# A change to a kernel

A Trainium2 kernel in raw Bass. Each change is traced through the code before it is run; then its result is given, and at the end why.

## The inputs

From the reference program:

~~~python
kernel_name = 'mk_flamingo_gated_d2_seqx_r8_1b9f37'
~~~

The reference program's inputs, by name, type and shape:

~~~text
x: float32 [16, 128, 256]
ctx_1024: float32 [16, 128, 128]
mask_BxS2_bf1: bool [16, 128]
g_xattn: float32 [2]
g_ffn: float32 [2]
L0_xattn_Wq: float32 [256, 2048]
L0_xattn_Wk: float32 [128, 2048]
L0_xattn_Wv: float32 [128, 2048]
L0_xattn_Wo: float32 [2048, 256]
L0_xattn_gq: float32 [128]
L0_xattn_gk: float32 [128]
L0_ffn_gate_W_packed: int32 [2048, 128]
L0_ffn_gate_scales: float32 [2048, 8]
L0_ffn_up_W_packed: int32 [2048, 128]
L0_ffn_up_scales: float32 [2048, 8]
L0_ffn_down_W_packed: int32 [256, 1024]
L0_ffn_down_scales: float32 [256, 64]
L1_xattn_Wq: float32 [256, 2048]
L1_xattn_Wk: float32 [128, 1024]
L1_xattn_Wv: float32 [128, 1024]
L1_xattn_Wo: float32 [2048, 256]
L1_ffn_W_router: float32 [8, 256]
L1_ffn_W_sgate: float32 [1, 256]
L1_ffn_Ws_gate_up: float32 [256, 1408]
L1_ffn_Ws_down: float32 [704, 256]
L1_ffn_We_gate_up: float32 [8, 256, 352]
L1_ffn_We_down: float32 [8, 176, 256]
~~~

## The kernel

This version passes the check below. Parts that the changes do not touch are left out, as marked.

~~~python
from contextlib import ExitStack
import concourse.bass as bass
from concourse import mybir
F32 = mybir.dt.float32
F32R = mybir.dt.float32r
I32 = mybir.dt.int32
U8 = mybir.dt.uint8
F8 = mybir.dt.float8e3
ALU = mybir.AluOpType
ACT = mybir.ActivationFunctionType
AX = mybir.AxisListType
P = 128
B = 16
D = 256
KD = D // P
H = 16
GB = 4
G = B // GB
N = GB * P
QH = 4
NQ = H // QH
# ... lines 22 to 24 left out
I_SH, I_MOE, E = 704, 176, 8
NF0 = 2048
NF1 = I_SH + E * I_MOE
def f32(ap):
    return ap.bitcast(F32)
class Core:
    def __init__(self, nc, ctx):
        self.nc, self.ctx = nc, ctx
        self.x = self.sb("x_sb", [P, B, D])
        self.ident = self.sb("ident", [P, P])
# ... lines 35 to 37 left out
        self.bank = [ctx.enter_context(nc.psum_tensor(f"bank{i}", [P, N], F32)) for i in range(8)]
        self.sems = []
    def sem(self, name):
        self.sems.append(self.nc.alloc_semaphore(name))
        return self.sems[-1]
    def recycle_semaphores(self):
        self.nc.clear_and_free_semaphores(self.sems)
        self.sems = []
# ... lines 46 to 51 stand in the diff
    return nc.tensor.matmul(out, w[1], x[0], start=False, stop=stop)
def moments(nc, dve, m, bn, mv, sem):
# ... lines 54 to 60 left out
    nc.vector.scalar_tensor_tensor(out=mv[:, 5, :], in0=mv[:, 3, :], scalar=0.25, in1=mv[:, 3, :], op0=ALU.mult, op1=ALU.mult)
    nc.vector.tensor_scalar(mv[:, 6, :], mv[:, 4, :], 1.0 / D, EPS, ALU.mult, ALU.add).then_inc(sem("halves_ready"), 1)
# ... lines 63 to 69 stand in the diff
    kv = H if layer == 0 else SKV
    rep = H // kv
    nq_t = 0 if layer == 0 else KD * H // 4
    nk_t = 0 if layer == 0 else kv // 4
    nv_t = kv // 4
    with ExitStack() as ctx:
        def sb(name, shape, dt=F32):
            return ctx.enter_context(nc.sbuf_tensor(f"{name}_p{layer}", shape, dt))
        def sem(name):
            return core.sem(f"{name}_p{layer}")
# ... lines 80 to 85 left out
        filled, hi_done, raw_hi, drained = sem("bank_filled"), sem("hi_done"), sem("raw_hi_done"), sem("bank_drained")
        if layer == 1:
# ... lines 88 to 90 left out
            loaded_c, loaded_m, zeroed = sem("loaded_c"), sem("loaded_m"), sem("zeroed")
        else:
            small = sb("small", [P, 6])
            loaded_s, loaded_x, zeroed, ident_made, made = (sem(n) for n in ("loaded_s", "loaded_x", "zeroed", "ident_made", "made"))
# ... lines 95 to 99 left out
        with nc.Block() as block:
            @block.sync
            def _(sp):
                if layer == 0:
                    sp.dma_start(small[:, 0:2], a["g_xattn"].partition_broadcast(P)).then_inc(loaded_s, 16)
# ... lines 105 to 123 left out
                def _(pool):
                    nc.gpsimd.memset(core.ident[:, :], 0.0).then_inc(zeroed, 1)
                    nc.gpsimd.memset(core.half[:, :], -0.5).then_inc(made, 1)
                    nc.gpsimd.memset(core.ones[:, :], 1.0).then_inc(made, 1)
                    pool.wait_ge(zeroed, 1)
                    nc.gpsimd.affine_select(out=core.ident[:, :], in_=core.ident[:, :], compare_op=ALU.not_equal,
                                            fill=1.0, base=0, pattern=[[-1, P]], channel_multiplier=1).then_inc(ident_made, 1)
                    pool.wait_ge(made, 2)
# ... lines 132 to 198 left out
            def _(dve):
# ... lines 200 to 212 left out
                for n, (kind, i) in enumerate(units):
# ... lines 214 to 222 left out
                    nc.vector.tensor_tensor(target(kind, i, 1), bank_view(n, kind), f32(target(kind, i, 0)),
                                            ALU.subtract).then_inc(drained, 1)
def quad_order(layer, j):
# ... lines 226 to 232 left out
    order = []
    for word in text.split():
# ... lines 235 to 240 left out
RING = ("X", "CT", "K", "Q", "KT", "SSQ", "E")
DRAINED = {"Kc": "K", "Qc": "Q", "KTc": "KT"}
def orders_of(layer):
# ... lines 244 to 255 left out
    start += [s for s in quad_order(layer, NQ) if s[0] not in ("W", "OUT", "E")]
    body = [s for j in range(1, NQ + 1) for s in quad_order(layer, j)]
    last = [s for j in range(1, NQ) for s in quad_order(layer, j)
# ... lines 259 to 266 stand in the diff
        def pair(name, shape):
            return [sb(f"{name}_{p}", shape, F32R) for p in ("hi", "lo")]
        sems = {}
        def sem(name):
            if name not in sems:
                sems[name] = core.sem(f"{name}_a{L}")
            return sems[name]
        q = sb("q", [P, 2, QH, N])
        probs = sb("probs", [P, 2, QH, P])
        pt = pair("pt", [P, QH * P])
        pc = pair("pc", [P, 2, GB, QH, P])
        xt = pair("xt", [P, KD, N])
# ... lines 279 to 284 stand in the diff
        nmax = sb("nmax", [P, 2, QH])
        nbias = sb("nbias", [P, 2, QH])
        den = sb("den", [P, 2, QH])
# ... lines 288 to 294 stand in the diff
            ct = pair("ct", [P, GB, P])
            k_ss = sb("k_ss", [P, GB * QH])
            k_r = sb("k_r", [P, GB * QH])
# ... lines 298 to 304 stand in the diff
        root = float(P) ** -0.5
        def quads(g, j):
            return g * NQ + j
        def nth(per, m, i):
            return m * per + (i + 1)
        def round_of(name, g, j):
            if name in PROJ:
                return quads(g, j + 1)
            if name in NEXT:
                return g + 1
            if name in ("OUT", "E"):
                return g
            return quads(g, j)
        per = {"X": 2, "CT": 2, "K": 4, "Q": 4, "KT": 4, "SSQ": 4, "E": 2}
        filled = {n: sem(f"{n.lower()}_filled") for n in per}
        released = {"X": sem("x_split"), "CT": sem("ct_split"), "K": sem("k_copied"), "Q": sem("q_copied"), "KT": sem("kt_copied"),
                    "SSQ": sem("ssq_copied"), "E": sem("x_updated")}
        orders = orders_of(L)
        rings = {}
        for part, order in orders.items():
            ring = [s for s in order if s[0] in RING]
# ... lines 326 to 336 left out
        with nc.Block() as block:
            @block.sync
            def _(sp):
                def load(g):
# ... lines 341 to 346 stand in the diff
            @block.tensor
            def _(pe):
                def bank_free(part, g, step):
                    ring, slots = rings[part]
                    at = ring.index(step)
                    if at < 2 and part == "start":
                        return proj_bank[slots[step]]
                    before, gb = (ring, g) if at >= 2 else (rings["body"][0], g - 1)
                    n, i, j = before[at - 2]
                    pe.wait_ge(released[n], nth(per[n], round_of(n, gb, j), i))
                    return proj_bank[slots[step]]
                def step(part, g, name, i, j):
# ... lines 359 to 371 left out
                    elif name == "K":
                        if i % 2 == 0:
                            pe.wait_ge(sem("ct_split"), nth(2, g + (j + 1) // NQ, i // 2))
                        t = (j + 1) % NQ
                        cols = slice(t * QH * P, (t + 1) * QH * P)
                        last = three_pass(nc, bank[:, :], [c[:, i, :] for c in ct], [k[:, cols] for k in w["k"]], True, True)
                    elif name == "Q":
                        if i == 0:
                            pe.wait_ge(sem("x_split"), nth(2, g + (j + 1) // NQ, 1))
# ... lines 381 to 418 left out
                        pe.wait_ge(sem("pc_ready"), m * 4 + i + credit("pc_ready"))
# ... lines 420 to 424 left out
                            pe.wait_ge(sem("pc_ready"), nth(4, m - 1, GB - 1) + credit("pc_ready"))
                        if i == 0 and j == 1:
                            pe.wait_ge(sem("out_read"), 2 * g + credit("out_read"))
# ... lines 428 to 435 left out
                            pe.wait_ge(sem("out_read"), 2 * g + 2 + credit("out_read"))
# ... lines 437 to 465 left out
                        act.wait_ge(sem("k_summed"), nth(4, m, i) - 2 + credit("k_summed"))
# ... lines 467 to 484 left out
                            nc.scalar.activation(out_sb[:, e, :], out_t[e][:, :], ACT.Copy).then_inc(sem("out_read"), 1)
# ... lines 486 to 493 left out
                act.sem_inc(sem("out_read"), credit("out_read"))
# ... lines 495 to 497 left out
            def _(dve):
                def step(part, g, name, i, j):
# ... lines 500 to 527 left out
                                                ALU.add).then_inc(sem("k_summed"), 1)
                    elif name == "KN":
                        dve.wait_ge(sem("k_summed"), nth(4, m, GB - 1) + credit("k_summed"))
# ... lines 531 to 555 left out
                        nc.vector.tensor_tensor(lo, c_bank[:, :], f32(hi), ALU.subtract).then_inc(sem("pc_ready"), 1)
# ... lines 557 to 565 left out
                    elif name == "E":
                        dve.wait_ge(filled[name], nth(2, m, i))
# ... lines 568 to 570 left out
                for first in ["pc_ready"] + (["k_summed"] if L == 0 else []):
                    dve.sem_inc(sem(first), credit(first))
# ... lines 573 to 575 left out
            def _(pool):
                def step(part, g, name, i, j):
# ... lines 578 to 581 left out
                    elif name == "R":
                        pool.wait_ge(sem("rden_ready"), nth(4, m, i))
# ... lines 584 to 589 left out
                    elif name == "KH":
                        pool.wait_ge(sem("k_copied"), nth(4, m, i))
# ... lines 592 to 594 left out
                    elif name == "SSQ":
                        pool.wait_ge(sem("ssq_copied"), nth(4, m, i))
                        nc.gpsimd.tensor_tensor(q_r[:, (j + 1) % 2, i, :], q_ss[:, i, :], core.half[:, 0:GB], ALU.pow).then_inc(sem("q_norm_ready"), 1)
                step.engine = pool
                walk(step)
def flamingo(nc, a, out):
# ... lines 601 to 606 stand in the diff
                def sb(name, shape, dt=F32):
                    return ctx.enter_context(nc.sbuf_tensor(f"{name}{layer}", shape, dt))
                w = {"q": pair("wq", [P, KD, H * P]), "vo": pair("wvo", [P, H, D])}
# ... lines 610 to 612 left out
                else:
                    w["ctx_t"] = sb("ctx_t", [P, B * P])
                    w["bias"] = sb("bias", [P, B * P], F32R)
                    w["bias_row"] = sb("bias_row", [P, P], F32R)
# ... lines 617 to 624 stand in the diff
    BLOCK = 32
    CODE_BITS = 0xB8 - 256 << 24
    CH = 1024
    chunks = [(m, half) for m in range(3) for half in range(2)]
    with ExitStack() as ctx:
        def sb(name, shape, dt=F32):
            return ctx.enter_context(nc.sbuf_tensor(f"{name}_dq", shape, dt))
        def sem(name):
            return core.sem(f"{name}_dq")
        words = [sb(f"words{m}", [P, 2 * CH], I32) for m in range(3)]
# ... lines 635 to 637 left out
        loaded = [sem(f"loaded{m}") for m in range(3)]
        scaled, shifted, placed, ready, filled, hi_done, drained = (
            sem(n) for n in ("scaled", "shifted", "placed", "ready", "filled", "hi_done", "drained"))
        units = [(c, u) for c in range(len(chunks)) for u in range(4)]
        with nc.Block() as block:
            def target(c, u, part):
                m, half = chunks[c]
                if m < 2:
                    cols = slice((half * 8 + 2 * u) * P, (half * 8 + 2 * u + 2) * P)
                    return targets[m][part][:, :, cols].rearrange("p k (t n) -> p t k n", n=P)
                return targets[2][part][:, 4 * u:4 * u + 4, half * P:(half + 1) * P]
            def view(n):
# ... lines 650 to 653 left out
            def _(sp):
                for m in range(3):
                    sp.dma_start(words[m][:, :], packed[m]).then_inc(loaded[m], 16)
                    sp.dma_start(scale[m][:, :], scales[m]).then_inc(loaded[m], 16)
            @block.gpsimd
            def _(pool):
                for c, (m, half) in enumerate(chunks):
                    if c >= 2:
                        pool.wait_ge(filled, 4 * (c - 1))
                    if half == 0:
                        pool.wait_ge(scaled, m + 1)
                    for nib in range(2):
                        pool.wait_ge(placed, 2 * c + nib + 1)
                        v = value[:, c % 2, :].rearrange("p (b e n) -> p b e n", e=BLOCK // 2, n=2)[:, :, :, nib]
                        quarter = codes[:, c % 2, nib, :].bitcast(F8).rearrange("p (b e n) -> p b e n", e=BLOCK // 2, n=4)[:, :, :, 3]
                        blocks = 2 * CH // BLOCK
                        sc = scale[m][:, half * blocks:(half + 1) * blocks].unsqueeze(2).to_broadcast([P, blocks, BLOCK // 2])
                        nc.gpsimd.tensor_tensor(v, quarter, sc, ALU.mult).then_inc(ready, 1)
            @block.vector
            def _(dve):
                def split(n):
                    c, u = units[n]
                    dve.wait_ge(hi_done, n + 1)
                    nc.vector.tensor_tensor(target(c, u, 1), view(n), f32(target(c, u, 0)), ALU.subtract).then_inc(drained, 1)
                for c, (m, half) in enumerate(chunks):
                    dve.wait_ge(loaded[m], 32)
# ... lines 680 to 683 left out
                    word = words[m][:, half * CH:(half + 1) * CH]
# ... lines 685 to 697 left out
            def _(pe):
                for n, (c, u) in enumerate(units):
                    pe.wait_ge(ready, 2 * c + 2)
                    if n >= 8:
                        pe.wait_ge(drained, n - 7)
                    for a in range(4):
                        t = 4 * u + a
                        last = nc.tensor.transpose(core.bank[n % 8][:, a * P:(a + 1) * P], value[:, c % 2, t * P:(t + 1) * P], core.ident[:, :])
                    last.then_inc(filled, 1)
            @block.scalar
            def _(act):
# ... lines 709 to 801 stand in the diff
    with ExitStack() as ctx:
        def sb(name, shape, dt=F32):
            return ctx.enter_context(nc.sbuf_tensor(f"{name}_f{L}", shape, dt))
        def pair(name, shape):
            return [sb(f"{name}_{p}", shape, F32R) for p in ("hi", "lo")]
        sems = {}
        def sem(name):
            if name not in sems:
                sems[name] = core.sem(f"{name}_f{L}")
# ... lines 811 to 818 stand in the diff
                return v.rearrange("(e p) c -> p e c", p=P)
            names = ("gate", "up", "down")
            packed = [rows(a["L0_ffn_gate_W_packed"]), rows(a["L0_ffn_up_W_packed"]), tiled(a["L0_ffn_down_W_packed"])]
# ... lines 822 to 832 stand in the diff
        hid = sb("hid", [P, 2, N])
        hs = pair("hs", [P, LAG + 1, N])
        out_sb = sb("out_sb", [P, KD, N])
        if L == 1:
# ... lines 837 to 843 left out
            prob, factor = sb("prob", [P, GB, E]), sb("factor", [P, GB, NF])
# ... lines 845 to 864 stand in the diff
        for part, order in orders.items():
            ring = [s for s in order if s[0] in per]
            shift = len(ring) % 2 if part == "start" else 0
            rings[part] = ring, {s: (n + shift) % 2 for n, s in enumerate(ring)}
# ... lines 869 to 890 stand in the diff
            @block.tensor
            def _(pe):
                def bank_free(part, g, step):
# ... lines 894 to 912 stand in the diff
                        for b in range(GB):
                            last = nc.tensor.transpose(bank[:, b * P:(b + 1) * P], xn[:, b, i * P:(i + 1) * P], core.ident[:, :])
# ... lines 915 to 920 stand in the diff
                            for k in range(KD):
                                last = three_pass(nc, banks[i % 2][:, :], [v[:, k, i * P:(i + 1) * P] for v in w[key]],
# ... lines 923 to 936 stand in the diff
                        last.then_inc(sem("down_done"), 1)
# ... lines 938 to 949 stand in the diff
                                              k == 0, k == KD - 1)
                    elif name == "RTT":
                        pe.wait_ge(released["RT"], m + 1)
# ... lines 953 to 957 left out
                            last = nc.tensor.transpose(bank[:, b * P:(b + 1) * P], w["factors"][:, b, :], core.ident[:, :])
                    else:
                        return
                    last.then_inc(filled[name], 1)
                step.engine = pe
# ... lines 963 to 977 stand in the diff
                        if i:
                            split_hi(g, i - 1)
                    elif name == "FLUSH":
                        split_hi(g, NT - 1)
                    elif name == "OUT":
                        act.wait_ge(sem("down_done"), g * NT + NT)
                        for e in range(KD):
                            nc.scalar.activation(out_sb[:, e, :], out_t[e][:, :], ACT.Copy).then_inc(sem("out_read"), 1)
                    elif name == "RT":
                        act.wait_ge(filled["RT"], m + 1)
                        nc.scalar.activation(logit_t[:, :], bank[:, :], ACT.Copy).then_inc(released["RT"], 1)
                    elif name == "RTT":
# ... lines 990 to 1000 stand in the diff
            def _(dve):
                CHAIN = 11
                def router_factors(m, bank):
                    steps = [0]
                    def chained(ins):
                        steps[0] += 1
                        ins.then_inc(sem("router_step"), 1)
                        dve.wait_ge(sem("router_step"), m * CHAIN + steps[0])
                    nc.vector.tensor_copy(logit[:, :, :], bank[:, :].rearrange("p (b r) -> p b r", r=P)[:, :, 0:NF]).then_inc(released["RTT"], 1)
                    dve.wait_ge(released["RTT"], m + 1)
                    chained(nc.vector.tensor_reduce(lmax[:, :], logit[:, :, 1:NF], AX.X, ALU.max))
                    nc.vector.tensor_scalar(shifted[:, :, 0:1], logit[:, :, 0:1], -1.0, None, ALU.mult)
                    nc.vector.tensor_tensor(shifted[:, :, 1:NF], logit[:, :, 1:NF], lmax[:, :].unsqueeze(2).to_broadcast([P, GB, E]),
                                            ALU.subtract).then_inc(sem("shifted_ready"), 1)
# ... lines 1015 to 1024 left out
                    chained(nc.vector.tensor_tensor(ties[:, :, :, :], ties[:, :, :, :], w["tri"][:, :, :].unsqueeze(1).to_broadcast([P, GB, E, E]), ALU.mult))
# ... lines 1026 to 1029 left out
                    assert steps[0] == CHAIN
                    nc.vector.tensor_copy(logit[:, :, :], factor[:, :, :]).then_inc(sem("factor_ready"), 1)
# ... lines 1032 to 1044 stand in the diff
                        moments(nc, dve, m, bn, mv, sem)
                    elif name == "LNB":
                        dve.wait_ge(sem("rstd_ready"), m + 1)
                        for b in range(GB):
                            last = nc.vector.tensor_scalar(xn[:, b, :], flat(core.x[:, bass.ds(m * GB + b, 1), :]), mv[:, 0, b:b + 1],
                                                           rstd[:, b:b + 1], ALU.subtract, ALU.mult)
                        last.then_inc(sem("xn_ready"), 1)
                    elif name == "X":
# ... lines 1053 to 1060 stand in the diff
                            split_lo(g, i - 1)
# ... lines 1062 to 1090 stand in the diff
        "L0_xattn_Wq", "L0_xattn_Wk", "L0_xattn_Wv", "L0_xattn_Wo", "L0_xattn_gq", "L0_xattn_gk",
        "L0_ffn_gate_W_packed", "L0_ffn_gate_scales", "L0_ffn_up_W_packed", "L0_ffn_up_scales",
# ... lines 1093 to 1110 left out
~~~

## The check

Each version is built for the chip and then run in the instruction-level simulator with its race detector on. The run must end, and the outputs must be finite and agree with the reference within bounds. A version can fail by a data race, a semaphore race, a deadlock, NaN or inf, wrong values, a read of memory that it has not written, or a refusal by the build. The simulator fills memory that was never written with NaN and refuses most reads of bytes that still belong to an earlier tile. The race detector takes semaphore waits and drains, with what follows from them, as order. Queue order serves between TensorE's matmuls and transposes, except in the row-tile case below; on another engine it does not order a compute instruction's write after an earlier compute instruction's read, whatever the distance. It also counts as data races, when nothing orders them, two engines on one PSUM bank and 32-partition quadrant, reads included; two matmuls from different row tiles of one tiling mode into one bank and quadrant; and two Pool instructions in which different Q7 cores both read or both write the same 16 partitions, the cores being counted from each operand's start partition. A wait on an engine's compute instruction covers its earlier compute instructions. Most reads of SBUF or PSUM bytes last written under another tensor's name are refused, padding included.

## Change 1, to the kernel above

~~~diff
--- before.py
+++ after.py
@@ -46,6 +46,10 @@
         self.nc.all_engine_barrier()
     def sb(self, name, shape, dt=F32):
         return self.ctx.enter_context(self.nc.sbuf_tensor(name, shape, dt))
+    def two_views(self, name, shape, ctx):
+        offset = (self.nc.sbuf_base + 31) // 32 * 32
+        rounded = ctx.enter_context(self.nc.sbuf_tensor(f"{name}_lo", shape, F32R))
+        return self.nc.alloc_sbuf_tensor_at(f"{name}_raw", shape, F32, offset=offset), rounded
 def three_pass(nc, out, w, x, start, stop):
     nc.tensor.matmul(out, w[0], x[0], start=start, stop=False)
     nc.tensor.matmul(out, w[0], x[1], start=False, stop=False)
@@ -63,7 +67,7 @@
     dve.wait_ge(sem("halves_ready"), m * 2 + 2)
     nc.vector.tensor_tensor(mv[:, 1, :], mv[:, 6, :], mv[:, 5, :], ALU.add).then_inc(sem("moments_ready"), 1)
 def credit(name):
-    return {"k_summed": 2, "E": 1, "pc_ready": 1, "out_read": 1, "h_ready": 1}.get(name, 0)
+    return {"k_summed": 2, "pc_ready": 1, "out_read": 1}.get(name, 0)
 def flat(ap):
     return ap.rearrange("p a b -> p (a b)")
 def prepare_attention(nc, core, layer, Wq, Wk, Wv, Wo, w, a):
@@ -259,8 +263,9 @@
             if s[0] not in NEXT and not (j == NQ - 1 and s[0] in PROJ) and s[2] < NQ]
     last += each(NQ, "W") + [("OUT", 0, NQ), ("E", 0, NQ), ("E", 1, NQ)]
     return {"start": start, "body": body, "last": last}
-def attention(nc, core, layer, w, ctx_dram):
+def attention(nc, core, layer, w, a, gate_up):
     L = layer
+    ctx_dram = a["ctx_1024"]
     with ExitStack() as ctx:
         def sb(name, shape, dt=F32):
             return ctx.enter_context(nc.sbuf_tensor(f"{name}_a{L}", shape, dt))
@@ -279,6 +284,7 @@
         cn = pair("cn", [P, GB, P])
         ctx_raw = sb("ctx_raw", [P, GB, P])
         out_sb = sb("out_sb", [P, KD, N])
+        xn = out_sb[:, :, :].rearrange("p k (b d) -> p (k b) d", d=D)
         bn = sb("bn", [P, GB, 6])
         mv = sb("mv", [P, 7, GB])
         rstd = sb("rstd", [P, GB])
@@ -288,7 +294,6 @@
         rden = sb("rden", [P, 2, QH])
         if L == 0:
             q_sq = sb("q_sq", [P, QH, N])
-            xn = q_sq[:, 2:4, :].rearrange("p a (t d) -> p (a t) d", d=D)
             k_raw = sb("k_raw", [P, GB, QH * P])
             k_sq = sb("k_sq", [P, 2, QH * P])
             kt = sb("kt", [P, GB, QH * P])
@@ -298,7 +303,6 @@
             q_ss = sb("q_ss", [P, QH, GB])
             q_r = sb("q_r", [P, 2, QH, GB])
         else:
-            xn = sb("xn", [P, GB, D])
             cm = sb("cm", [P, GB, P])
         out_t = core.bank[0:2]
         proj_bank, s_bank, t_bank, c_bank = core.bank[2:4], core.bank[4:6], core.bank[6], core.bank[7]
@@ -341,6 +345,8 @@
                     src = ctx_dram[bass.ds(g * GB, GB)].rearrange("b s c -> s b c")
                     sp.dma_start(ctx_raw[:, :, :], src).then_inc(sem("ctx_loaded"), 16)
                 load(0)
+                if L == 1:
+                    load_gate_up(sp, a, [raw for raw, _ in gate_up[0]], gate_up[1])
                 with sp.Fori(1, G) as g:
                     sp.wait_ge(sem("cn_ready"), g)
                     load(g)
@@ -601,6 +607,10 @@
     with ExitStack() as whole:
         core = Core(nc, whole)
         for layer in range(2):
+            gate_up = None
+            if layer == 1:
+                tiles = (NF1 + P - 1) // P
+                gate_up = [core.two_views(f"w_{n}", [P, KD, tiles * P], whole) for n in ("gate", "up")], core.sem("gate_up_loaded")
             with ExitStack() as ctx:
                 def pair(name, shape):
                     return [ctx.enter_context(nc.sbuf_tensor(f"{name}_{p}{layer}", shape, F32R)) for p in ("hi", "lo")]
@@ -617,8 +627,8 @@
                     w["mask_col"] = sb("mask_col", [P, B])
                 prepare_attention(nc, core, layer, a[f"L{layer}_xattn_Wq"], a[f"L{layer}_xattn_Wk"], a[f"L{layer}_xattn_Wv"],
                                   a[f"L{layer}_xattn_Wo"], w, a)
-                attention(nc, core, layer, w, a["ctx_1024"])
-            feed_forward(nc, core, layer, a, out)
+                attention(nc, core, layer, w, a, gate_up)
+            feed_forward(nc, core, layer, a, out, gate_up)
             if layer == 0:
                 core.recycle_semaphores()
 def dequantise_stage(nc, core, packed, scales, targets):
@@ -709,93 +719,14 @@
                 for n, (c, u) in enumerate(units):
                     act.wait_ge(filled, n + 1)
                     nc.scalar.activation(target(c, u, 0), view(n), ACT.Copy).then_inc(hi_done, 1)
-def split_stage(nc, core, a, w):
-    NT = w["gate"][0].shape[2] // P
-    with ExitStack() as ctx:
-        def sb(name, shape, dt=F32):
-            return ctx.enter_context(nc.sbuf_tensor(f"{name}_sp", shape, dt))
-        def sem(name):
-            return core.sem(f"{name}_sp")
-        raw = [sb("gate_raw", [P, KD, NF1]), sb("up_raw", [P, KD, NF1])]
-        d_raw = sb("down_raw", [P, NT, D])
-        router = sb("router_raw", [P, D])
-        owner_f = sb("owner_f", [P, NT * P])
-        loaded, loaded_d, loaded_r = sem("loaded"), sem("loaded_d"), sem("loaded_r")
-        zeroed, owned, hi_done, filled, router_zero = sem("zeroed"), sem("owned"), sem("hi_done"), sem("filled"), sem("router_zero")
-        full, tail = divmod(I_SH, P)
-        with nc.Block() as block:
-            @block.sync
-            def _(sp):
-                for s in range(2):
-                    sp.dma_start(raw[s][:, :, 0:I_SH], a["L1_ffn_Ws_gate_up"][:, s * I_SH:(s + 1) * I_SH].rearrange("(k c) n -> c k n", c=P)).then_inc(loaded, 16)
-                    for k in range(KD):
-                        sp.dma_start(raw[s][:, k, I_SH:NF1].rearrange("p (e n) -> p e n", e=E),
-                                     a["L1_ffn_We_gate_up"][:, k * P:(k + 1) * P, s * I_MOE:(s + 1) * I_MOE].rearrange("e c n -> c e n")).then_inc(loaded, 16)
-                experts = a["L1_ffn_We_down"].rearrange("e i d -> (e i) d")
-                sp.wait_ge(zeroed, 1)
-                sp.dma_start(d_raw[:, 0:full, :], a["L1_ffn_Ws_down"][0:full * P].rearrange("(t p) d -> p t d", p=P)).then_inc(loaded_d, 16)
-                sp.dma_start(d_raw[0:tail, full, :], a["L1_ffn_Ws_down"][full * P:I_SH]).then_inc(loaded_d, 16)
-                sp.dma_start(d_raw[tail:P, full, :], experts[0:P - tail]).then_inc(loaded_d, 16)
-                rest = E * I_MOE - (P - tail)
-                sp.dma_start(d_raw[:, full + 1:NT - 1, :], experts[P - tail:P - tail + rest // P * P].rearrange("(t p) d -> p t d", p=P)).then_inc(loaded_d, 16)
-                sp.dma_start(d_raw[0:rest % P, NT - 1, :], experts[E * I_MOE - rest % P:E * I_MOE]).then_inc(loaded_d, 16)
-                sp.wait_ge(router_zero, 1)
-                sp.dma_start(router[0:1, :], a["L1_ffn_W_sgate"]).then_inc(loaded_r, 16)
-                sp.dma_start(router[1:1 + E, :], a["L1_ffn_W_router"]).then_inc(loaded_r, 16)
-            @block.gpsimd
-            def _(pool):
-                nc.gpsimd.memset(d_raw[:, NT - 1, :], 0.0).then_inc(zeroed, 1)
-                nc.gpsimd.memset(router[:, :], 0.0).then_inc(router_zero, 1)
-                nc.gpsimd.memset(owner_f[:, :], 0.0).then_inc(owned, 1)
-                n = 1
-                shared = owner_f[:, 0:I_SH]
-                experts = owner_f[:, I_SH:NF1].rearrange("p (e n) -> p e n", e=E)
-                for first in (0, E + 1):
-                    for view, pattern, base in ((shared, [[0, I_SH]], -first), (experts, [[-1, E], [0, I_MOE]], -first - 1)):
-                        pool.wait_ge(owned, n)
-                        nc.gpsimd.affine_select(out=view, in_=view, compare_op=ALU.not_equal, fill=1.0, base=base,
-                                                pattern=pattern, channel_multiplier=1).then_inc(owned, 1)
-                        n += 1
-                pool.wait_ge(owned, n)
-                nc.gpsimd.memset(w["tri"][:, :, :], 1.0).then_inc(owned, 1)
-                pool.wait_ge(owned, n + 1)
-                nc.gpsimd.affine_select(out=w["tri"][:, :, :], in_=w["tri"][:, :, :], compare_op=ALU.is_gt, fill=0.0, base=0,
-                                        pattern=[[1, E], [-1, E]], channel_multiplier=0)
-                nc.gpsimd.memset(w["factors"][:, :, :], 0.0)
-            @block.tensor
-            def _(pe):
-                pe.wait_ge(loaded_r, 32)
-                for k in range(KD):
-                    last = nc.tensor.transpose(core.bank[0][:, k * P:(k + 1) * P], router[:, k * P:(k + 1) * P], core.ident[:, :])
-                last.then_inc(filled, 1)
-            @block.scalar
-            def _(act):
-                act.wait_ge(loaded, 16 * 6)
-                for k in range(KD):
-                    for s, name in enumerate(("gate", "up")):
-                        nc.scalar.activation(w[name][0][:, k, 0:NF1], raw[s][:, k, :], ACT.Copy).then_inc(hi_done, 1)
-                act.wait_ge(loaded_d, 16 * 5)
-                nc.scalar.activation(flat(w["down"][0][:, :, :]), flat(d_raw[:, :, :]), ACT.Copy).then_inc(hi_done, 1)
-                act.wait_ge(filled, 1)
-                nc.scalar.activation(flat(w["router"][0][:, :, :]), core.bank[0][:, 0:D], ACT.Copy).then_inc(hi_done, 1)
-                act.wait_ge(owned, 5)
-                nc.scalar.activation(w["owner"][:, :], owner_f[:, :], ACT.Copy)
-            @block.vector
-            def _(dve):
-                for name in ("gate", "up"):
-                    for part in range(2):
-                        nc.vector.memset(f32(w[name][part][:, :, NF1:NT * P]), 0.0)
-                n = 0
-                for k in range(KD):
-                    for s, name in enumerate(("gate", "up")):
-                        n += 1
-                        dve.wait_ge(hi_done, n)
-                        nc.vector.tensor_tensor(w[name][1][:, k, 0:NF1], raw[s][:, k, :], f32(w[name][0][:, k, 0:NF1]), ALU.subtract)
-                dve.wait_ge(hi_done, n + 1)
-                nc.vector.tensor_tensor(flat(w["down"][1][:, :, :]), flat(d_raw[:, :, :]), f32(flat(w["down"][0][:, :, :])), ALU.subtract)
-                dve.wait_ge(hi_done, n + 2)
-                nc.vector.tensor_tensor(flat(w["router"][1][:, :, :]), core.bank[0][:, 0:D], f32(flat(w["router"][0][:, :, :])), ALU.subtract)
-def feed_forward(nc, core, layer, a, out_dram):
+def load_gate_up(dma, a, raw, loaded):
+    shared, experts = a["L1_ffn_Ws_gate_up"], a["L1_ffn_We_gate_up"]
+    for s in range(2):
+        dma.dma_start(raw[s][:, :, 0:I_SH], shared[:, s * I_SH:(s + 1) * I_SH].rearrange("(k c) n -> c k n", c=P)).then_inc(loaded, 16)
+        for k in range(KD):
+            dma.dma_start(raw[s][:, k, I_SH:NF1].rearrange("p (e n) -> p e n", e=E),
+                          experts[:, k * P:(k + 1) * P, s * I_MOE:(s + 1) * I_MOE].rearrange("e c n -> c e n")).then_inc(loaded, 16)
+def feed_forward(nc, core, layer, a, out_dram, gate_up=None):
     L = layer
     NT = (NF0 if L == 0 else NF1 + P - 1) // P
     LAG = 2
@@ -811,8 +742,8 @@
             return sems[name]
         bn, mv = sb("bn", [P, GB, 6]), sb("mv", [P, 7, GB])
         rstd = sb("rstd", [P, GB])
-        w = {"gate": pair("w_gate", [P, KD, NT * P]), "up": pair("w_up", [P, KD, NT * P]), "down": pair("w_down", [P, NT, D])}
         if L == 0:
+            w = {"gate": pair("w_gate", [P, KD, NT * P]), "up": pair("w_up", [P, KD, NT * P]), "down": pair("w_down", [P, NT, D])}
             def rows(v):
                 return v.rearrange("(t p) c -> p t c", p=P)
             def tiled(v):
@@ -822,11 +753,14 @@
             scales = [rows(a["L0_ffn_gate_scales"]), rows(a["L0_ffn_up_scales"]), tiled(a["L0_ffn_down_scales"])]
             dequantise_stage(nc, core, packed, scales, [w[n] for n in names])
         else:
+            views = {"gate": gate_up[0][0], "up": gate_up[0][1], "down": core.two_views("w_down", [P, NT, D], ctx)}
+            w_raw = {n: raw for n, (raw, _) in views.items()}
+            w = {n: [sb(f"w_{n}_hi", lo.shape, F32R), lo] for n, (_, lo) in views.items()}
             w["router"] = pair("w_router", [P, KD, P])
             w["owner"] = sb("owner", [P, NT * P], F32R)
             w["tri"] = sb("tri", [P, E, E])
             w["factors"] = sb("factors", [P, GB, P])
-            split_stage(nc, core, a, w)
+            router_raw = sb("router_raw", [P, D])
         xt = pair("xt", [P, KD, B * P])
         xn = sb("xn", [P, GB, D])
         act_g = sb("act_g", [P, 2, N])
@@ -845,20 +779,27 @@
             above, ties = sb("above", [P, GB, E, E]), sb("ties", [P, GB, E, E])
             rank = sb("rank", [P, GB, E])
         out_t, misc, g_bank, u_bank = core.bank[0:2], core.bank[2:4], core.bank[4:6], core.bank[6:8]
-        nxt = [("LNA", 0), ("LNB", 0), ("X", 0), ("X", 1)]
+        ahead = {3: ["LNA 0"], 5: ["LNB 0"], 6: ["X 0", "X 1"]}
         if L == 1:
-            nxt += [("RT", 0), ("RTT", 0), ("FT", 0)]
-        at = {3: nxt[:1], 5: nxt[1:2], 6: nxt[2:4], 8: nxt[4:5], 9: nxt[5:6], 12: nxt[6:7]}
-        def group_order(last):
+            ahead.update({8: ["RT 0"], 9: ["RTT 0"], 12: ["FT 0"]})
+        def steps(*words, groups=0):
+            return [(word.split()[0], int(word.split()[1]), groups) for word in words]
+        def group_order(first_tile, prepare, split):
             order = []
-            for i in range(NT):
-                order += [("GU", i)] + ([("F", i)] if L == 1 else []) + [("A", i)] + ([("D", i - LAG)] if i >= LAG else [])
-                if not last:
-                    order += at.get(i, [])
-            return order + [("FLUSH", 0)] + [("D", i) for i in range(NT - LAG, NT)] + [("OUT", 0), ("E", 0), ("E", 1)]
-        orders = {"start": nxt, "body": group_order(False), "last": group_order(True)}
-        per = {"X": 2, "RT": 1, "RTT": 1, "FT": 1, "F": NT, "E": 2}
-        NEXT_STEPS = ("LNA", "LNB", "X", "RT", "RTT", "FT")
+            for i in range(first_tile, NT):
+                order += steps(f"GU {i}", *([f"F {i}"] if L == 1 else []), f"A {i}", *([f"D {i - LAG}"] if i >= LAG else []))
+                if split and i % 2 == 0 and i + 4 < NT:
+                    order += steps(f"SW {i // 2 + 2}")
+                if prepare:
+                    order += steps(*ahead.get(i, []), groups=1)
+            return order + steps("FLUSH 0", *(f"D {i}" for i in range(NT - LAG, NT)), "OUT 0", "E 0", "E 1")
+        if L == 0:
+            start = steps("LNA 0", "LNB 0", "X 0", "X 1") + group_order(0, True, False)
+        else:
+            start = steps("LNA 0", "LNB 0", "SW 0", "X 0", "X 1", "SR 0", "GU 0", "RT 0", "GU 1", "RTT 0", "FT 0", "F 0", "A 0",
+                          "SW 1", "F 1", "A 1", "SW 2") + group_order(2, True, True)
+        orders = {"start": start, "body": group_order(0, True, False), "last": group_order(0, False, False)}
+        per = {"X": 2, "SR": 1, "RT": 1, "RTT": 1, "FT": 1, "F": NT, "E": 2}
         filled = {n: sem(f"{n.lower()}_filled") for n in per if L == 1 or n in ("X", "E")}
         released = {n: sem(f"{n.lower()}_released") for n in filled}
         rings = {}
@@ -869,22 +810,37 @@
         assert len(rings["body"][0]) % 2 == 0
         def nth(n, m, i):
             return m * n + (i + 1)
-        def round_of(name, g):
-            return g + 1 if name in NEXT_STEPS else g
         def walk(emit):
             for s in orders["start"]:
-                emit("start", -1, *s)
-            with emit.engine.Fori(0, G - 1) as g:
+                emit("start", 0, *s)
+            with emit.engine.Fori(1, G - 1) as g:
                 for s in orders["body"]:
                     emit("body", g, *s)
             for s in orders["last"]:
                 emit("last", G - 1, *s)
+        def wait_past(engine, semaphore, count):
+            if not isinstance(count, int) or count > 0:
+                engine.wait_ge(semaphore, count)
         with nc.Block() as block:
             if L == 1:
                 @block.sync
                 def _(sp):
+                    sp.wait_ge(sem("router_zeroed"), 1)
+                    sp.dma_start(router_raw[0:1, :], a["L1_ffn_W_sgate"]).then_inc(sem("router_loaded"), 16)
+                    sp.dma_start(router_raw[1:1 + E, :], a["L1_ffn_W_router"]).then_inc(sem("router_loaded"), 16)
+                    full, tail = divmod(I_SH, P)
+                    rest = E * I_MOE - (P - tail)
+                    shared, experts = a["L1_ffn_Ws_down"], a["L1_ffn_We_down"].rearrange("e i d -> (e i) d")
+                    raw = w_raw["down"]
+                    sp.wait_ge(sem("down_zeroed"), 1)
+                    for part, rows in ((raw[:, 0:full, :], shared[0:full * P].rearrange("(t p) d -> p t d", p=P)),
+                                       (raw[0:tail, full, :], shared[full * P:I_SH]),
+                                       (raw[tail:P, full, :], experts[0:P - tail]),
+                                       (raw[:, full + 1:NT - 1, :], experts[P - tail:P - tail + rest // P * P].rearrange("(t p) d -> p t d", p=P)),
+                                       (raw[0:rest % P, NT - 1, :], experts[E * I_MOE - rest % P:E * I_MOE])):
+                        sp.dma_start(part, rows).then_inc(sem("down_loaded"), 16)
                     with sp.Fori(0, G) as g:
-                        sp.wait_ge(released["E"], g * 2 + 2 + credit("E"))
+                        sp.wait_ge(released["E"], g * 2 + 2)
                         sp.dma_start(out_dram[bass.ds(g * GB, GB)].rearrange("b s d -> s b d"),
                                      core.x[:, bass.ds(g * GB, GB), :]).then_inc(sem("stored"), 16)
                     sp.wait_ge(sem("stored"), 16 * G)
@@ -894,19 +850,15 @@
                     ring, slots = rings[part]
                     k = ring.index(step)
                     if k >= 2:
-                        n, i = ring[k - 2]
-                        pe.wait_ge(released[n], nth(per[n], round_of(n, g), i) + credit(n))
+                        n, i, groups = ring[k - 2]
+                        pe.wait_ge(released[n], nth(per[n], g + groups, i))
                     elif part != "start":
-                        pe.wait_ge(released["E"], g * 2 + credit("E"))
-                        if L == 1:
-                            pe.wait_ge(released["FT"], g + 1)
-                        else:
-                            pe.wait_ge(released["X"], 2 * g + 2)
+                        pe.wait_ge(released["E"], nth(2, g - 1, k))
                     return misc[slots[step]]
-                def step(part, g, name, i):
-                    m = round_of(name, g)
+                def step(part, g, name, i, groups):
+                    m = g + groups
                     if name in per:
-                        bank = bank_free(part, g, (name, i))
+                        bank = bank_free(part, g, (name, i, groups))
                     if name == "X":
                         if i == 0:
                             pe.wait_ge(sem("xn_ready"), m + 1)
@@ -915,6 +867,8 @@
                     elif name == "GU":
                         if i == 0:
                             pe.wait_ge(released["X"], 2 * g + 2)
+                        if L == 1 and part == "start" and i % 2 == 0:
+                            pe.wait_ge(sem("gate_up_split"), i + 2)
                         for key, banks, read in (("gate", g_bank, "gate_read"), ("up", u_bank, "up_read")):
                             if i >= 2:
                                 pe.wait_ge(sem(read), g * NT + (i - 1))
@@ -923,14 +877,22 @@
                                                   [v[:, k, bass.ds(g * N, N)] for v in xt], k == 0, k == KD - 1)
                         last.then_inc(sem("up_filled"), 1)
                         return
+                    elif name == "SR":
+                        pe.wait_ge(sem("router_loaded"), 32)
+                        for k in range(KD):
+                            last = nc.tensor.transpose(bank[:, k * P:(k + 1) * P], router_raw[:, k * P:(k + 1) * P], core.ident[:, :])
                     elif name == "F":
+                        if part == "start" and i == 0:
+                            pe.wait_ge(sem("owner_made"), 5)
                         if i == 0:
                             pe.wait_ge(released["FT"], g + 1)
                         last = nc.tensor.matmul(bank[:, :], w["owner"][:, i * P:(i + 1) * P], ft[:, bass.ds(g * N, N)], start=True, stop=True)
                     elif name == "D":
-                        pe.wait_ge(sem("h_ready"), g * NT + i + 1 + credit("h_ready"))
+                        pe.wait_ge(sem("h_ready"), g * NT + i + 1)
+                        if L == 1 and part == "start" and i % 2 == 0:
+                            pe.wait_ge(sem("down_split"), i // 2 + 1)
                         if i == 0:
-                            pe.wait_ge(sem("out_read"), 2 * g + credit("out_read"))
+                            wait_past(pe, sem("out_read"), 2 * g)
                         for e in range(KD):
                             last = three_pass(nc, out_t[e][:, :], [v[:, i, e * P:(e + 1) * P] for v in w["down"]],
                                               [v[:, i % (LAG + 1), :] for v in hs], i == 0, i == NT - 1)
@@ -938,12 +900,14 @@
                         return
                     elif name == "E":
                         if i == 0:
-                            pe.wait_ge(sem("out_read"), 2 * g + 2 + credit("out_read"))
+                            pe.wait_ge(sem("out_read"), 2 * g + 2)
                         for t in range(2):
                             for e in range(KD):
                                 last = nc.tensor.transpose(bank[:, (t * KD + e) * P:(t * KD + e + 1) * P],
                                                            out_sb[:, e, (2 * i + t) * P:(2 * i + t + 1) * P], core.ident[:, :])
                     elif name == "RT":
+                        if part == "start":
+                            pe.wait_ge(released["SR"], 1)
                         pe.wait_ge(released["X"], 2 * m + 2)
                         for k in range(KD):
                             last = three_pass(nc, bank[:, :], [v[:, k, :] for v in w["router"]], [v[:, k, bass.ds(m * N, N)] for v in xt],
@@ -963,15 +927,30 @@
                 walk(step)
             @block.scalar
             def _(act):
+                def weights_hi(i):
+                    tiles, cols = slice(2 * i, min(2 * i + 2, NT)), slice(2 * i * P, min(2 * i + 2, NT) * P)
+                    if i == 0:
+                        act.wait_ge(gate_up[1], 16 * 6)
+                        act.wait_ge(sem("padded"), 2)
+                    for name in ("gate", "up"):
+                        nc.scalar.activation(w[name][0][:, :, cols], w_raw[name][:, :, cols], ACT.Copy).then_inc(sem("gate_up_hi"), 1)
+                    if i == 0:
+                        act.wait_ge(sem("down_loaded"), 16 * 5)
+                    nc.scalar.activation(w["down"][0][:, tiles, :], w_raw["down"][:, tiles, :], ACT.Copy).then_inc(sem("down_hi"), 1)
                 def split_hi(g, i):
                     act.wait_ge(released["F"] if L == 1 else sem("up_read"), g * NT + i + 1)
                     nc.scalar.activation(hs[0][:, i % (LAG + 1), :], hid[:, i % 2, :], ACT.Copy).then_inc(sem("h_hi_ready"), 1)
-                def step(part, g, name, i):
-                    m = round_of(name, g)
-                    bank = misc[rings[part][1][(name, i)]] if name in per else None
+                def step(part, g, name, i, groups):
+                    m = g + groups
+                    bank = misc[rings[part][1][(name, i, groups)]] if name in per else None
                     if name == "X":
                         act.wait_ge(filled[name], nth(2, m, i))
                         nc.scalar.activation(xt[0][:, i, bass.ds(m * N, N)], bank[:, :], ACT.Copy).then_inc(sem("x_hi_ready"), 1)
+                    elif name == "SW":
+                        weights_hi(i)
+                    elif name == "SR":
+                        act.wait_ge(filled["SR"], 1)
+                        nc.scalar.activation(flat(w["router"][0][:, :, :]), bank[:, 0:D], ACT.Copy).then_inc(sem("router_hi"), 1)
                     elif name == "A":
                         act.wait_ge(sem("up_filled"), g * NT + i + 1)
                         nc.scalar.activation(act_g[:, i % 2, :], g_bank[i % 2][:, :], ACT.Gelu_apprx_tanh if L == 0 else ACT.Silu).then_inc(sem("gate_read"), 1)
@@ -990,11 +969,12 @@
                         act.wait_ge(sem("shifted_ready"), m + 1)
                         nc.scalar.activation(flat(expd[:, :, :]), flat(shifted[:, :, :]), ACT.Exp).then_inc(sem("exp_ready"), 1)
                         act.wait_ge(sem("factor_ready"), m + 1)
+                        if part == "start":
+                            act.wait_ge(sem("factors_zeroed"), 1)
                         nc.scalar.activation(w["factors"][:, :, 0:NF].bitcast(F32R), factor[:, :, :], ACT.Copy).then_inc(sem("factor_hi_ready"), 1)
                     elif name == "FT":
                         act.wait_ge(filled["FT"], m + 1)
                         nc.scalar.activation(ft[:, bass.ds(m * N, N)], bank[:, :], ACT.Copy).then_inc(released["FT"], 1)
-                act.sem_inc(sem("out_read"), 1)
                 step.engine = act
                 walk(step)
             @block.vector
@@ -1032,13 +1012,22 @@
                     dve.wait_ge(sem("factor_hi_ready"), m + 1)
                     nc.vector.tensor_tensor(w["factors"][:, :, NF:2 * NF], factor[:, :, :], w["factors"][:, :, 0:NF],
                                             ALU.subtract).then_inc(sem("factors_ready"), 1)
+                def weights_lo(i):
+                    tiles, cols = slice(2 * i, min(2 * i + 2, NT)), slice(2 * i * P, min(2 * i + 2, NT) * P)
+                    for s, name in enumerate(("gate", "up")):
+                        hi, lo = (v[:, :, cols] for v in w[name])
+                        dve.wait_ge(sem("gate_up_hi"), 2 * i + s + 1)
+                        nc.vector.tensor_tensor(lo, w_raw[name][:, :, cols], f32(hi), ALU.subtract).then_inc(sem("gate_up_split"), 1)
+                    hi, lo = (v[:, tiles, :] for v in w["down"])
+                    dve.wait_ge(sem("down_hi"), i + 1)
+                    nc.vector.tensor_tensor(lo, w_raw["down"][:, tiles, :], f32(hi), ALU.subtract).then_inc(sem("down_split"), 1)
                 def split_lo(g, i):
                     dve.wait_ge(sem("h_hi_ready"), g * NT + i + 1)
                     s = i % (LAG + 1)
                     nc.vector.tensor_tensor(hs[1][:, s, :], hid[:, i % 2, :], f32(hs[0][:, s, :]), ALU.subtract).then_inc(sem("h_ready"), 1)
-                def step(part, g, name, i):
-                    m = round_of(name, g)
-                    bank = misc[rings[part][1][(name, i)]] if name in per else None
+                def step(part, g, name, i, groups):
+                    m = g + groups
+                    bank = misc[rings[part][1][(name, i, groups)]] if name in per else None
                     if name == "LNA":
                         for b in range(GB):
                             nc.vector.bn_stats(bn[:, b, :], flat(core.x[:, bass.ds(m * GB + b, 1), :])).then_inc(sem("stats_ready"), 1)
@@ -1053,8 +1042,14 @@
                         dve.wait_ge(sem("x_hi_ready"), nth(2, m, i))
                         nc.vector.tensor_tensor(xt[1][:, i, bass.ds(m * N, N)], bank[:, :], f32(xt[0][:, i, bass.ds(m * N, N)]),
                                                 ALU.subtract).then_inc(released["X"], 1)
+                    elif name == "SW":
+                        weights_lo(i)
+                    elif name == "SR":
+                        dve.wait_ge(sem("router_hi"), 1)
+                        nc.vector.tensor_tensor(flat(w["router"][1][:, :, :]), bank[:, 0:D], f32(flat(w["router"][0][:, :, :])),
+                                                ALU.subtract).then_inc(released["SR"], 1)
                     elif name == "A":
-                        dve.wait_ge(sem("h_ready"), g * NT + max(i - 1, 0) + credit("h_ready"))
+                        wait_past(dve, sem("h_ready"), g * NT + max(i - 1, 0))
                         dve.wait_ge(sem("gate_read"), g * NT + i + 1)
                         nc.vector.tensor_tensor(hid[:, i % 2, :], act_g[:, i % 2, :], u_bank[i % 2][:, :], ALU.mult).then_inc(sem("up_read"), 1)
                         if i:
@@ -1062,29 +1057,53 @@
                         if L == 1:
                             dve.wait_ge(filled["F"], g * NT + i + 1)
                             dve.wait_ge(sem("up_read"), g * NT + i + 1)
-                            nc.vector.tensor_tensor(hid[:, i % 2, :], hid[:, i % 2, :], misc[rings[part][1][("F", i)]][:, :],
+                            nc.vector.tensor_tensor(hid[:, i % 2, :], hid[:, i % 2, :], misc[rings[part][1][("F", i, 0)]][:, :],
                                                     ALU.mult).then_inc(released["F"], 1)
                     elif name == "FLUSH":
                         split_lo(g, NT - 1)
                     elif name == "RTT":
                         dve.wait_ge(filled["RTT"], m + 1)
+                        if part == "start":
+                            dve.wait_ge(sem("tri_made"), 2)
                         router_factors(m, bank)
                     elif name == "E":
                         dve.wait_ge(filled[name], nth(2, g, i))
                         here = flat(core.x[:, bass.ds(g * GB + 2 * i, 2), :])
                         nc.vector.scalar_tensor_tensor(out=here, in0=bank[:, :], scalar=core.gates[:, 2 + L:3 + L], in1=here,
                                                        op0=ALU.mult, op1=ALU.add).then_inc(released[name], 1)
-                dve.sem_inc(released["E"], 1)
-                dve.sem_inc(sem("h_ready"), 1)
+                if L == 1:
+                    for name in ("gate", "up"):
+                        nc.vector.memset(w_raw[name][:, :, NF1:NT * P], 0.0).then_inc(sem("padded"), 1)
                 step.engine = dve
                 walk(step)
+            def router_masks(pool):
+                owner = w["owner"]
+                n = 1
+                nc.gpsimd.memset(f32(owner[:, :]), 0.0).then_inc(sem("owner_made"), 1)
+                shared, experts = owner[:, 0:I_SH], owner[:, I_SH:NF1].rearrange("p (e n) -> p e n", e=E)
+                for first in (0, E + 1):
+                    for view, pattern, base in ((shared, [[0, I_SH]], -first), (experts, [[-1, E], [0, I_MOE]], -first - 1)):
+                        pool.wait_ge(sem("owner_made"), n)
+                        nc.gpsimd.affine_select(out=view, in_=f32(view), compare_op=ALU.not_equal, fill=1.0, base=base,
+                                                pattern=pattern, channel_multiplier=1).then_inc(sem("owner_made"), 1)
+                        n += 1
+                nc.gpsimd.memset(w["tri"][:, :, :], 1.0).then_inc(sem("tri_made"), 1)
+                pool.wait_ge(sem("tri_made"), 1)
+                nc.gpsimd.affine_select(out=w["tri"][:, :, :], in_=w["tri"][:, :, :], compare_op=ALU.is_gt, fill=0.0, base=0,
+                                        pattern=[[1, E], [-1, E]], channel_multiplier=0).then_inc(sem("tri_made"), 1)
             @block.gpsimd
             def _(pool):
-                def step(part, g, name, i):
-                    m = round_of(name, g)
+                def step(part, g, name, i, groups):
+                    m = g + groups
                     if name == "LNA":
                         pool.wait_ge(sem("moments_ready"), m + 1)
                         nc.gpsimd.tensor_tensor(rstd[:, :], mv[:, 1, :], core.half[:, 0:GB], ALU.pow).then_inc(sem("rstd_ready"), 1)
+                    elif name == "SR":
+                        router_masks(pool)
+                if L == 1:
+                    nc.gpsimd.memset(router_raw[:, :], 0.0).then_inc(sem("router_zeroed"), 1)
+                    nc.gpsimd.memset(w_raw["down"][:, NT - 1, :], 0.0).then_inc(sem("down_zeroed"), 1)
+                    nc.gpsimd.memset(w["factors"][:, :, :], 0.0).then_inc(sem("factors_zeroed"), 1)
                 step.engine = pool
                 walk(step)
 _INS = ["x", "ctx_1024", "mask_BxS2_bf1", "g_xattn", "g_ffn",
~~~

### Trace

1. The diff, hunk by hunk.
   - `two_views` adds a raw F32 and a rounded F32R tensor on one SBUF offset.
   - `credit` loses `E` and `h_ready`.
   - `attention` takes `a` and `gate_up`. `xn` becomes a view of `out_sb` in both layers.
   - The attention SP queue loads gate and up raw weights for layer 1.
   - `flamingo` allocates those views and `gate_up_loaded`.
   - `split_stage` goes; `load_gate_up` comes.
   - `feed_forward` gets steps SW and SR, a prefix for group 0, `Fori(1, G - 1)`, exact waits, and masks made on Pool.

2. `xn` is `out_sb` [128,2,512] seen as [128,4,256], and strides 512 and 256 merge. Can OUT overwrite rows that X still reads? PROJ at j=3 already belongs to the next group, since `quads(g, j + 1)` gives g*4+4, so X(g+1) precedes its Q steps. The `start` filter and `last` place OUT and E at j=4. OUT's data comes from W matmuls that follow X on TensorE, and matmuls complete in order. The next LNB write follows DVE's `filled["E"]` wait, which covers the E transposes and, through `out_read`, the ACT copies. The text of `quad_order` is left out, but the printed rounds fit this order.

3. Space in layer 1 attention, in bytes.
   - wq and wvo pairs 65536, `ctx_t` 8192, `bias` 8192, `bias_row` 512, `mask_col` 64: 82496.
   - q 16384, probs 4096, pt 4096, pc 32768, xt 8192, cn 4096, ctx_raw 2048, out_sb 4096, cm 2048: 77824.
   - small tiles about 384, x 16384, ident 512.
   - gate and up: NF1 = 2112, 17 tiles, 2*2176*4 = 17408 each, 34816.

   The sum is 212416 against about 212,800. `half`, `ones` and the gates stand in left-out lines and must fit in about 400. The 4096 of the old layer-1 `xn` had to go for this. It is tight, and the printed lines show no overflow.

4. `two_views`: does a read meet another name's bytes? DMA writes raw columns 0:2112, and DVE memsets raw 2112:2176 with `padded` 2. ACT waits `gate_up[1]` 96 (six DMAs of 16) and `padded` 2, then reads raw. DVE waits `gate_up_hi` 2i+s+1, reads the same raw columns and writes lo in place element for element. Later SW steps read raw columns not yet rewritten. TensorE reads only hi and lo. Names stay consistent, provided `sbuf_base` rounded to 32 is where the next tensor lands, which is builder behaviour.

5. Gate and up loads start in the attention block, after the preparation, into bytes owned by `whole`. The semaphore is allocated after layer 0's recycle. Their only wait is for all 96, so partial counts mean nothing.

6. Down: Pool zeroes raw row 16, SP waits `down_zeroed`, and five DMAs give 80. full, tail = 5, 64; rest = 1408-64 = 1344, which is ten tiles plus 64 rows. Tiles 6..15 are ten, and 64 rows go to tile 16. ACT waits 80. All covered.

7. SW coverage: SW 0, 1, 2, then `group_order(2, True, True)` at i = 2,4,...,12 gives SW 3..8. The last takes `min(18, 17)`, tile 16 alone. GU 0 waits split 2 (SW 0), GU 2 waits 4 (SW 1), GU 16 waits 18 (SW 8, issued after A 12). D 0 waits `down_split` 1 and D 16 waits 9. Nine SW steps supply nine.

8. Rings in layer 1. Start: X0 X1 SR RT RTT FT (6), F (17), next-group items (5), E (2) = 30, even, shift 0. Body: 24, last: 19. Body k=0 waits E count 2(g-1)+1, the previous user of slot 0; k=1 waits 2(g-1)+2. At g=1 these are 1 and 2. Does dropping the FT and X waits lose anything? F 0 waits `released["FT"]` g+1 itself, and GU 0 waits X. In start, RT waits X1 (2), RTT waits SR (1), F 0 waits RTT, F 1 waits FT. Layer 0's start ring X0 X1 X0 X1 E0 E1 has distinct keys because the tuple carries `groups`.

9. Can the start order deadlock? TensorE: X0 X1 SR GU0 RT GU1 RTT FT F0 F1 GU2. ACT: SW0 X0 X1 SR RT RTT FT A0 SW1 A1 SW2. DVE: LNA LNB SW0 X0 X1 SR RTT A0 SW1 A1 SW2. SW0 needs only DMAs and pads. GU0 needs SW0 and X. RT waits `released["SR"]` 1. Pool's SR follows LNA 0 and makes masks that F0 (`owner_made` 5 = 1+4) and RTT (`tri_made` 2) await. No cycle appears.

10. Credits removed. `wait_past` skips a literal zero. Group 0, A 0 and A 1 need no `h_ready`; A 2 waits 1, which protects hid[0]. Group 1 A 0 waits 17, and A16 used hid[0] as NT is odd. `out_read` gives 2 per group: D 0 waits 2g and E waits 2g+2. SP's store waits 2g+2 on E. The middle trip g=2 prepares m=3; the last prepares none.

11. hs has three slots. `split_hi(i-1)` runs after `up_filled` i+1, and D(i-4), the slot's earlier reader, precedes GU i on TensorE. The Trainium skill (TensorE: Matmul & The Clock Gate) states that matmuls complete in program order. g_bank at a new group follows D 16's `h_ready` wait, so the 17th `gate_read` is in. Both are ordered.

12. Pool work: the owner memset and four `affine_select` are each separated by `owner_made` waits, so no core-to-core hazard is left. `f32(view)` in and F32R out share bytes in one instruction. The owner's pad is a memset through `f32`, as hi and lo pads were. Whether the builder takes an F32R `affine_select` output is not printed; the engine is an SBUF writer and the element size is 4. `factors` is zeroed before ACT's write by `factors_zeroed` 1, and TensorE inherits that through DVE's wait on ACT.

13. Router: `router_zeroed` precedes both DMAs, and TensorE waits 32. ACT reads the SR bank, and DVE reads it only after `router_hi`. No two engines meet in it.

14. Weighing. No count or order fails in the printed lines. The riskiest new access is DVE writing lo over raw that ACT reads, closed by `dve.wait_ge(sem("gate_up_hi"), 2 * i + s + 1)`. What remains is a build refusal, from the few hundred bytes of slack or the F32R mask output. The forecast is a pass.

Verdict before the run: it passes the check (chance of passing: 75 in 100).

### Result

The version passed the check.

## Why change 1 passed

A near version deadlocked:

~~~text
DeadlockException: Deadlock detected!
simulate(): machine quiescent with 21 timeline(s) still parked — deadlock:
  core 0 I-10300: parked on SemWait { wait: SyncWait { sync_type: semaphore, id: 181, ant_name: Some("gate_up_hi_f1"), wait_mode: sem_ge_imm, wait_value: Some(7), wait_reg: None }, receive_overhead_ns: 7 }
  core 0 I-11021: parked on SemWait { wait: SyncWait { sync_type: semaphore, id: 193, ant_name: Some("moments_ready_f1"), wait_mode: sem_ge_imm, wait_value: Some(2), wait_reg: None }, receive_overhead_ns: 35 }
[cut]
~~~

From that version to this one:

~~~diff
--- before.py
+++ after.py
@@ -798,5 +798,5 @@
         else:
             start = steps("LNA 0", "LNB 0", "SW 0", "X 0", "X 1", "SR 0", "GU 0", "RT 0", "GU 1", "RTT 0", "FT 0", "F 0", "A 0",
-                          "SW 1", "F 1", "A 1") + group_order(2, True, True)
+                          "SW 1", "F 1", "A 1", "SW 2") + group_order(2, True, True)
         orders = {"start": start, "body": group_order(0, True, False), "last": group_order(0, False, False)}
         per = {"X": 2, "SR": 1, "RT": 1, "RTT": 1, "FT": 1, "F": NT, "E": 2}
~~~

The easiest place to break is the schedule of weight splits in layer 1's first group. DVE waits for an absolute index, `dve.wait_ge(sem("gate_up_hi"), 2 * i + s + 1)`, while ACT adds 2 per SW step whatever its index. So the SW steps must run 0, 1, 2, ... with none missing.

`group_order(2, True, True)` emits `SW {i // 2 + 2}` at even i from 2 to 12, that is SW 3 to SW 8. The prefix must therefore supply SW 0, SW 1 and SW 2, and `"SW 2"` closes it. SW 3 then waits for 7 and 8, and ACT's fourth SW step brings the count from 6 to 8. TensorE's waits fit too: GU 4 needs `gate_up_split` 6, GU 16 needs 18, and D 16 needs `down_split` 9, from nine SW steps.

The near version lacked only that word. At SW 3 DVE waited for 7, as the message prints, while ACT's SW 0, 1 and 3 could give only 6. ACT's next SW, SW 4, lies behind A 4, which needs GU 4 and so a `gate_up_split` of 6 from DVE, which had given 4. DVE never reached the next LNA, which fits the parked wait for `moments_ready_f1` at 2. The deciding rule comes from the code: a wait for an absolute count needs every earlier increment.

The trace in hindsight. The forecast was right. Step 7 decided it: it counted SW 0, 1, 2 plus SW 3..8 as nine and matched them to the waits of GU and D, though it did not work out DVE's own wait of 7 at SW 3. Step 2 rested on the left-out text of `quad_order`. Step 3 left about 400 bytes for tiles whose lines are left out, step 4 assumed where `sbuf_base` places the next tensor, and step 12 left the F32R output of `affine_select` open. The pass settles that the build accepts the space and the F32R output and that no race was reported on `out_sb`; it settles nothing about the chip.

To carry over. When a change splits work into numbered steps spread between a hand-written prefix and a generated loop, list the indices that both emit and check that they run without a gap against each wait computed from the index.
